# Pooled attention layer followed by a top-two mixture of experts

A Trainium2 kernel in raw Bass, and a series of changes to it. Each change is traced through the code, then its result is given.

With `D` 256, `S` 1024 and eight batches, the kernel treats 8192 tokens as `NT` = 64 tiles of 128 rows and runs one program per engine, ordered only by semaphores. Tokens are normalised, routed, and scattered as fp16 halves into `sorted_dram`; 71 tiles of 256 sorted rows then pass through gather transposes, gate and up matmuls, `silu_hi`, `hidden` and `copy_out` into `y_dram`. In the tail, gpsimd gathers each tile's two expert rows into `YG`, the scalar engine runs `first_expert` and `gate`, the vector engine runs `ffn` and `result`, and the tensor engine fills `psAtt` from `XC` and `WE`. The sync engine loads `XR` and `XC` and stores `OB`, four slots each. Counts such as `s_f`, `s_o` and `s_ofree` begin with a credit, so that the first tiles can use the slots before any release.

## The inputs

The reference program's inputs, by name, type and shape:

~~~text
L0_attn_hidden_states: float32 [8, 1024, 256]
L0_attn_Wq: float32 [256, 256]
L0_attn_bq: float32 [256]
L0_attn_Wqa: float32 [256, 16]
L0_attn_bqa: float32 [16]
L0_attn_Wk: float32 [256, 256]
L0_attn_bk: float32 [256]
L0_attn_Wka: float32 [256, 16]
L0_attn_bka: float32 [16]
L0_attn_Wt: float32 [256, 256]
L0_attn_bt: float32 [256]
L0_ffn_router_w: float32 [256, 8]
L0_ffn_w1: float32 [8, 256, 512]
L0_ffn_w3: float32 [8, 256, 512]
L0_ffn_w2: float32 [8, 512, 256]
~~~

## The kernel

This version passes the check below. Parts that the changes do not touch are left out, as marked.

~~~python
import concourse.bass as bass
from concourse import mybir
from contextlib import ExitStack
def recurrent_attention_moe(
    nc: bass.Bass,
    x_in: bass.AP,
    Wq_in: bass.AP,
    bq_in: bass.AP,
    Wqa_in: bass.AP,
    bqa_in: bass.AP,
    Wk_in: bass.AP,
    bk_in: bass.AP,
    Wka_in: bass.AP,
    bka_in: bass.AP,
    Wt_in: bass.AP,
    bt_in: bass.AP,
    router_in: bass.AP,
    w1_in: bass.AP,
    w3_in: bass.AP,
    w2_in: bass.AP,
    out: bass.AP,
):
# ... lines 23 to 27 left out
    ALU = mybir.AluOpType
    ACT = mybir.ActivationFunctionType
    X = mybir.AxisListType.X
    ds = bass.ds
    P = 128
    B, S, D = x_in.shape
    H = bqa_in.shape[0]
    DH = D // H
    E, _, F = w1_in.shape
    T = B * S
    NT = T // P
    KC = D // P
    FC = F // P
    BT = 4
    NB = NT // BT
    GB = 4
    NG = B // GB
    BPG = NB // NG
    TPB = S // P
    HP = P // GB
    TS = 256
    SUB = TS // P
    NS = 2 * T // TS + E - 1
    RG = T + TS
    NR = 2 * NG
    BPR = NB // NR
    NTR = NT // NR
    EPS = 1e-5
    SCALE = float(DH) ** -0.5
    XSC = 1024.0
    XSC_LOG = 10
    CH = KC * F
    assert CH == FC * D and NS % 2 == 1 and E == BPG
    NCH = 3 * E
    LOADS = 2 + 1 + 2 * KC + 2 + 2 * GB
    FAR = -3.0e38
    RAW = 6208
    CREDIT = 2
    TQ = 4
    SHARES = ((3, 3), (3, 3), (3, 3), (3, 3))
    SPLITS, at = [], 0
    for shares in SHARES:
        SPLITS.append([range(at, at + shares[0]), range(at + shares[0], at + sum(shares))])
        at += sum(shares)
    assert at == NCH
    x_t = x_in.rearrange("b s d -> (b s) d").rearrange("(n p) d -> p n d", p=P)
    out_t = out.rearrange("b s d -> (b s) d").rearrange("(n p) d -> p n d", p=P)
    xs_dram = nc.dram_tensor("xs_dram", (T, 2 * D), fp16).ap()
    sorted_dram = nc.dram_tensor("sorted_dram", (E * RG, 2 * D), fp16).ap()
    y_dram = nc.dram_tensor("y_dram", (NS * TS, D), fp32).ap()
    y_t = y_dram.rearrange("(n p) d -> p n d", p=P)
    xt_dram = nc.dram_tensor("xt_dram", (T, D), fp32).ap()
    xt_t = xt_dram.rearrange("(n p) d -> p n d", p=P)
    xs_t = xs_dram.rearrange("(n p) d -> p n d", p=P)
    ctx = ExitStack()
    with ctx:
        def sb(name, shape, dt):
            return ctx.enter_context(nc.sbuf_tensor(name, shape, dt))
        def sem(name):
            return ctx.enter_context(nc.semaphore(name))
        WR = sb("weights", [P, (NCH + 1) * 2 * CH], fp16)
        XX = sb("xn_both_ways", [P, 2 * BPG * BT * D], fp32)
        RA = sb("work", [P, RAW], fp32)
        AT = sb("attention_work", [P, 6 * D], fp32)
# ... lines 92 to 107 left out
        sc = sb("sc", [P, 8], fp32)
        gcol = sb("gcol", [P, 2 * BT, 2], u32)
        small = sb("small", [P, 64], fp32)
        small_i = sb("small_i", [P, 16], i32)
        wmax = sb("wmax", [P, 3, E], fp32)
        rowidx = sb("rowidx", [P, NT, 2], u32)
        imp = sb("imp", [P, 2, NT], fp32)
        woff = sb("woff", [P, NS], i32)
# ... lines 116 to 120 left out
        def view(region, at, shape, dt=fp32):
            n = 1
            for s in shape:
                n *= s
            size = {fp16: 2, bf16: 2}.get(dt, 4)
            v = region[:, at:at + n * size // 4]
            if dt != fp32:
                v = v.bitcast(dt)
            if len(shape) == 1:
                return v
            names = "abcd"[:len(shape)]
            kw = {c: s for c, s in zip(names[1:], shape[1:])}
            return v.rearrange("p (" + " ".join(names) + ") -> p " + " ".join(names), **kw)
        def weight_view(chunk):
            return WR[:, (chunk + 1) * 2 * CH:(chunk + 2) * 2 * CH].bitcast(fp32)
        XN = view(XX, 0, [BPG * BT, D])
        XNf = view(XX, 0, [BPG * BT * D])
        XT = view(XX, BPG * BT * D, [BPG * BT * KC * P])
        itemp = view(XX, BPG * BT * D, [NS], i32)
        XTt = view(XX, BPG * BT * D, [BPG * BT, D])
        XT4 = view(XX, BPG * BT * D, [BPG * BT, KC, P])
        PR = view(AT, 0, [S])
        PT = view(AT, 0, [TPB, P])
        WA = view(AT, S, [KC, GB, HP])
        pxn = view(AT, S, [D])
        A = view(AT, S + D, [KC, P])
        pxT = view(AT, S + D, [KC, P])
        SQ = [view(AT, q * CH // 2, [CH], bf16) for q in range(2)]
        assert S == CH == 4 * D
        BW = BT * D
        XS = [view(RA, q * BW, [BT, 2, D], fp16) for q in range(2)]
        XTB = [view(RA, 2 * BW + q * BW, [BT, KC, P]) for q in range(2)]
        EJ = E * NTR
        IN_BLOCKS = NR - 2
        at_routing = [AT if part == IN_BLOCKS else RA[:, 2 * BW:4 * BW] for part in range(NR)]
        route = [([view(reg, n * EJ, [E, NTR]) for n in range(7)],
                  [view(reg, n * EJ, [EJ]) for n in range(7)],
                  [view(reg, 7 * EJ + n * NTR, [NTR]) for n in range(4)],
                  [view(reg, 7 * EJ + (4 + n) * NTR, [NTR], i32) for n in range(2)],
                  view(reg, 8 * EJ, [EJ], bf16)) for reg in at_routing]
        tb = [view(RA, 2 * BW + 9 * EJ + n * NS, [NS]) for n in range(3)]
        assert 6 * NTR <= EJ and 9 * EJ + 3 * NS <= 2 * BW and 9 * EJ <= 6 * D and 2 * EJ <= 512
        o = 4 * BW
        SC = [view(RA, o + q * BW, [BT, 2 * D], fp16) for q in range(2)]
        stats = [view(RA, o + 2 * BW + 32 * q, [BT, 6]) for q in range(2)]
        meanvar = [view(RA, o + 2 * BW + 32 * q + 24, [BT, 2]) for q in range(2)]
        assert o + 2 * BW + 64 <= RAW
        GX = [[view(XX, (2 * q + s) * D, [2, KC, P], fp16) for s in range(SUB)] for q in range(2)]
        GXf = [view(XX, 2 * q * D, [SUB, 2 * D], fp16) for q in range(2)]
        XG = [view(XX, 4 * D + q * 2 * TS, [2, KC, TS], fp16) for q in range(2)]
        o = 4 * D + 4 * TS
        assert SUB == 2
        SG = view(XX, o, [FC, TS])
        HH = [view(XX, o + (1 + q) * FC * TS, [2, FC, TS], fp16) for q in range(2)]
        oy = o + 3 * FC * TS
        YB = [view(XX, oy + q * SUB * D, [SUB, D]) for q in range(2)]
        ot = oy + 2 * SUB * D
        YG = [[view(XX, (2 * q + c) * D, [D]) for c in range(2)] for q in range(TQ)]
        assert 2 * TQ * D <= 4 * D + 4 * TS
        XR = [view(XX, ot + q * D, [D]) for q in range(TQ)]
        OB = [view(XX, ot + (4 + q) * D, [D]) for q in range(TQ)]
        SF = [view(XX, ot + (8 + q) * D, [D]) for q in range(TQ)]
        XC = [view(XX, ot + (12 + q) * D, [KC, P]) for q in range(TQ)]
        of = ot + 16 * D
        assert of >= BPG * BT * D
        BE = view(XX, of, [B, D])
        Wt = view(XX, of + B * D, [KC, D])
        WTP = [view(XX, of + (B + 2 + 2 * q) * D, [KC, D]) for q in range(2)]
        brow = view(XX, of + (B + 6) * D, [2, D])
        bqrep = view(XX, of + (B + 8) * D, [KC, P])
        assert of + (B + 9) * D <= 2 * BPG * BT * D
        WE = view(RA, 0, [B, KC, D])
        assert B * KC * D <= 4 * BW
        FF = [view(RA, 4 * BW + q * D, [D]) for q in range(TQ)]
        assert TQ * D <= 2 * BW
        PS = ctx.enter_context(nc.psum_tensor("PS", [P, 8, 512], fp32))
        psT = [PS[:, 2 * q:2 * q + 2, :].rearrange("p b (u t) -> p (b u) t", t=P) for q in range(2)]
        psTf = [PS[:, 2 * q:2 * q + 2, :].rearrange("p b n -> p (b n)") for q in range(2)]
        psS = PS[:, 4:6, :]
        psX = PS[:, 7, :]
        logits_at = 7 * 512 - (NR - 1) * NTR * E
        assert logits_at >= 6 * 512
        psL = PS[:, :, :].rearrange("p b n -> p (b n)")[:, logits_at:logits_at + NT * E].rearrange(
            "p (n e) -> p n e", e=E)
        bank = [5 if part == IN_BLOCKS else 2 for part in range(NR)]
        psRank = [PS[:, n, 0:EJ] for n in bank]
        psCnt = [PS[:, n, EJ:2 * EJ] for n in bank]
        psGU = [PS[:, f, :].rearrange("p (m t) -> p m t", m=2) for f in range(FC)]
        psXG = PS[:, 4:6, :].bitcast(fp16).rearrange("p b (c t) -> p b c t", t=TS)
        psY = PS[:, 6:8, :].rearrange("p b (s d) -> p b s d", d=D)
        psNorm = [PS[:, 4 + q, :] for q in range(2)]
        psAtt = [PS[:, q, 0:D] for q in range(TQ)]
        psEff = [PS[:, q, :].rearrange("p (c n) -> p c n", c=KC) for q in range(2)]
        psBe = [PS[:, 2 + q, 0:D] for q in range(2)]
        s_cl = sem("constants_loaded")
        s_cm = sem("constants_made")
        s_pc = sem("pool_chain")
        s_dc = sem("vector_chain")
        s_ac = sem("scalar_chain")
        s_turn = sem("pool_turn")
        s_vturn = sem("vector_turn")
        s_x = [sem(f"x_loaded{q}") for q in range(2)]
        s_var = sem("variance_ready")
        s_std = sem("std_ready")
# ... lines 225 to 270 left out
        s_hl = sem("hidden_lo_ready")
        s_y = sem("expert_out_done")
        s_yb = sem("expert_out_copied")
        s_yst = sem("expert_out_stored")
        s_yfree = sem("expert_out_free")
        s_wtp = sem("out_weights_scaled")
        s_eff = sem("out_weights_folded")
        s_we = sem("out_weights_ready")
        s_tc = sem("tail_column_ready")
        s_tl = sem("out_weights_loaded")
        s_bq = sem("query_bias_spread")
        s_fa = sem("first_expert_weighted")
        s_tg = [sem(f"tail_gathered{q}") for q in range(TQ)]
        s_tx = [sem(f"tail_x_loaded{q}") for q in range(TQ)]
        s_xtst = sem("xnT_stored")
        s_s = sem("attention_out_done")
        s_f = sem("ffn_out_ready")
        s_sf = sem("gate_ready")
        s_o = sem("out_ready")
        s_ost = [sem(f"out_stored{q}") for q in range(TQ)]
        s_ofree = sem("out_free")
        block = ctx.enter_context(nc.Block())
        class Chain:
            def __init__(self, eng, s):
                self.eng, self.s, self.n, self.off = eng, s, 0, None
            def __call__(self, ins):
                ins.then_inc(self.s, 1)
                self.n += 1
                self.eng.wait_ge(self.s, self.n if self.off is None else self.off + self.n)
            def enter(self, turn, steps):
                self.off, self.steps, self.at = turn * steps, steps, self.n
            def leave(self, turns):
                assert self.n - self.at == self.steps, (self.n - self.at, self.steps)
                self.n, self.off = self.at + self.steps * turns, None
        @block.sync
        def _(sp):
            def load_constants():
# ... lines 308 to 317 left out
                for m, src in enumerate((bqa_in, bka_in)):
                    for b in range(GB):
                        sp.dma_start(sbias[HP * b:HP * b + H, m:m + 1],
                                     src.rearrange("(n a) -> n a", a=1)).then_inc(s_cl, 16)
            def rows(ap, n, tiles=BT):
                return ap[:, n * tiles:(n + 1) * tiles, :] if isinstance(n, int) else ap[:, ds(n * tiles, tiles), :]
            def load_block(m, grp, q):
                sp.dma_start(rows(XN, m), rows(x_t, m + grp * BPG)).then_inc(s_x[q], 16)
            def store_block(i, grp, q, more):
                m = i * 2 + q
                sp.wait_ge(s_lo, m + (grp * BPG + 1))
                sp.dma_start(rows(xs_t, m + grp * BPG), XS[q].rearrange("p u c d -> p u (c d)")
                             ).then_inc(s_xsst[q], 16)
                if more:
                    load_block(m + 3, grp, 1 - q)
                sp.wait_ge(s_xsst[q], i * 16 + (grp * (BPG // 2) * 16 + 16))
                sp.sem_inc(s_xsfree, 1)
            def store_blocks(grp):
                sp.wait_ge(s_x[0], grp * (BPG // 2) * 16 + 16)
                load_block(2, grp, 0)
                with sp.Fori(0, BPG // 2 - 2) as i:
                    for q in range(2):
                        store_block(i, grp, q, True)
                store_block(BPG // 2 - 2, grp, 0, True)
                store_block(BPG // 2 - 2, grp, 1, False)
                for q in range(2):
                    store_block(BPG // 2 - 1, grp, q, False)
            def load_halves(i, q, first=False):
                if not first:
                    sp.wait_ge(s_sct[q], i * (2 * BT * 16))
                sp.dma_start(SC[q], rows(xs_t, i * 2 + q)).then_inc(s_scl[q], 16)
# ... lines 349 to 351 left out
            def store_transposes(grp):
                sp.wait_ge(s_xtb, BPG * (grp + 1))
                with sp.Fori(0, BPG // 2) as i:
                    sp.dma_start(xt_t[:, ds(i * (2 * BT) + grp * BPG * BT, 2 * BT), :], XTt[:, ds(i * (2 * BT), 2 * BT), :]
                                 ).then_inc(s_xtst, 16)
# ... lines 357 to 401 left out
            def row_of(t):
                src = rowoff[0:1, t:t + 1] if isinstance(t, int) else rowoff[0:1, ds(t, 1)]
                return sp.value_load(src, min_val=0, max_val=E * RG - TS)
            def load_tile(t, q, first=False):
                row = row_of(t)
                if not first:
                    sp.wait_ge(s_xgt, t - 1)
                sp.dma_start(GXf[q], sorted_dram[ds(row, TS), :].rearrange("(s p) d -> p s d", p=P)
                             ).then_inc(s_g[q], 16)
            def store_tile(t, q):
                sp.wait_ge(s_yb, t + (1 + CREDIT))
                sp.dma_start(rows(y_t, t, SUB), YB[q]).then_inc(s_yst, 16)
                sp.wait_ge(s_yst, t * 16 + 16)
                sp.sem_inc(s_yfree, 1)
            load_tile(0, 0, True)
            load_tile(1, 1, True)
            load_tile(2, 0)
            with sp.Fori(0, (NS - 3) // 2) as i:
                for q in range(2):
                    load_tile(i * 2 + (3 + q), 1 - q)
                    store_tile(i * 2 + q, q)
            for t in range(NS - 3, NS):
                store_tile(t, t % 2)
            def load_tail(j, q):
                at = slice(j, j + 1) if isinstance(j, int) else ds(j, 1)
                sp.dma_start(XR[q], x_t[:, at, :]).then_inc(s_tx[q], 16)
                sp.dma_start(XC[q], xt_t[:, at, :].rearrange("p a (c t) -> p (a c) t", c=KC)).then_inc(s_tx[q], 16)
            def store_tail(i, q):
                j = i * TQ + q
                sp.wait_ge(s_o, j + (1 + TQ))
                at = slice(j, j + 1) if isinstance(j, int) else ds(j, 1)
                sp.dma_start(out_t[:, at, :], OB[q]).then_inc(s_ost[q], 16)
            for q in range(TQ):
                load_tail(q, q)
            with sp.Fori(0, NT // TQ - 1) as i:
                for q in range(TQ):
                    store_tail(i, q)
                    load_tail(i * TQ + (TQ + q), q)
                    sp.wait_ge(s_ost[q], i * 16 + 16)
                    sp.sem_inc(s_ofree, 1)
            for q in range(TQ):
                store_tail(NT // TQ - 1, q)
            for q in range(TQ):
                sp.wait_ge(s_ost[q], NT // TQ * 16)
        @block.gpsimd
        def _(pool):
            ch = Chain(pool, s_pc)
            g = nc.gpsimd
            g.memset(Wqa[:, :, :], 0.0)
            g.memset(Wka[:, :, :], 0.0)
            g.memset(sbias[:, :], 0.0).then_inc(s_cm, 1)
            g.memset(identf[:, :], 0.0)
            g.memset(onesb[:, :], 1.0)
            g.memset(zerosh[:, :], 0.0)
            g.memset(notfirst[:, :], 1.0)
            g.iota(itemp, pattern=[[1, NS]], base=0, channel_multiplier=0)
# ... lines 458 to 463 left out
            g.affine_select(out=notfirst[:, :], in_=notfirst[:, :], compare_op=ALU.not_equal, fill=0.0, base=0,
                            pattern=[[1, NTR]], channel_multiplier=0)
            ch(g.affine_select(out=before[:, :], in_=onesb[:, :], compare_op=ALU.is_gt, fill=0.0,
                               base=0, pattern=[[1, P]], channel_multiplier=-1))
            ch(g.affine_select(out=headmask[:, :, :], in_=headmask[:, :, :], compare_op=ALU.is_ge, fill=0.0,
                               base=0, pattern=[[P, KC], [-DH, HP]], channel_multiplier=1))
            g.affine_select(out=headmask[:, :, :], in_=headmask[:, :, :], compare_op=ALU.is_ge, fill=0.0,
                            base=DH - 1, pattern=[[-P, KC], [DH, HP]], channel_multiplier=-1
                            ).then_inc(s_cm, 1)
            pool.sem_inc(s_xsfree, CREDIT)
            for s in (s_nm, s_nx, s_yb, s_yfree):
                pool.sem_inc(s, CREDIT)
            for s in (s_f, s_ofree, s_o):
                pool.sem_inc(s, TQ)
            def scatter(i, q):
                k = i * 2 + q
                pool.wait_ge(s_scl[q], i * 16 + 16)
                pool.sem_inc(s_turn, 1)
                cols = gcol[:, q * BT:(q + 1) * BT, :]
                g.tensor_copy(cols, rowidx[:, ds(k * BT, BT), :]).then_inc(s_col, 1)
                pool.wait_ge(s_col, k + 1)
                pool.sem_inc(s_turn, 1)
                for u in range(BT):
                    for c in range(2):
                        pool.indirect_dma_start(
                            out=sorted_dram, in_=SC[q][:, u, :], in_offset=None,
                            out_offset=bass.IndirectOffsetOnAxis(ap=gcol[:, q * BT + u, c:c + 1], axis=0)
                        ).then_inc(s_sct[q], 16)
            for part in range(NR):
                pool.wait_ge(s_slots, part + 1)
                with pool.Fori(0, BPR // 2) as i:
                    for q in range(2):
                        scatter(i + part * (BPR // 2), q)
            pool.wait_ge(s_slots, NR + 1)
            pool.wait_ge(s_yst, NS * 16)
            with pool.Fori(0, NT // TQ) as i:
                for q in range(TQ):
                    j = i * TQ + q
                    pool.wait_ge(s_f, j + 1)
                    pool.sem_inc(s_turn, 1)
                    g.tensor_copy(gcol[:, q, :], rowidx[:, ds(j, 1), :]).then_inc(s_tc, 1)
                    pool.wait_ge(s_tc, j + 1)
                    pool.sem_inc(s_turn, 1)
                    for c in range(2):
                        pool.indirect_dma_start(
                            out=YG[q][c], out_offset=None, in_=y_dram,
                            in_offset=bass.IndirectOffsetOnAxis(ap=gcol[:, q, c:c + 1], axis=0)
                        ).then_inc(s_tg[q], 16)
        @block.scalar
        def _(act):
            a = nc.scalar
            ch = Chain(act, s_ac)
            def load_expert(e, q):
                for m, src in enumerate((w1_in, w3_in, w2_in)):
                    of = src[e:e + 1] if isinstance(e, int) else src[ds(e, 1)]
                    of = of.rearrange("a (c p) n -> p (a c) n", p=P)
                    slot = e * 3 + (m + 1)
                    dst = (WR[:, slot * 2 * CH:(slot + 1) * 2 * CH] if isinstance(e, int) else
                           WR[:, ds(slot * (2 * CH), 2 * CH)]).bitcast(fp32)
                    act.dma_start(dst.rearrange("p (c n) -> p c n", c=of.shape[1]), of).then_inc(s_w[q], 16)
            load_expert(0, 0)
# ... lines 525 to 528 left out
            def hi(c):
                k = 1 if c % 3 == 2 else 0
                if c:
                    act.wait_ge(s_wlo, 2 * c - 1)
                for h in range(2):
                    at = c * 2 * CH + h * CH // 2
                    a.activation(WR[:, at:at + CH // 2], weight_view(c)[:, h * CH // 2:(h + 1) * CH // 2],
                                 ACT.Copy, scale=sc[:, k:k + 1]).then_inc(s_whi, 1)
            def attention(n, split, after_probs=lambda: None):
                act.wait_ge(s_A, n + 1)
                a.copy(A.rearrange("p c n -> p (c n)"), psX[:, 0:KC * P]).then_inc(s_Ac, 1)
# ... lines 540 to 542 left out
                a.activation(PR, psS.rearrange("p b n -> p (b n)"), ACT.Exp,
                             bias=small[:, 4:5], scale=SCALE, accum_out=small[:, 5:6]).then_inc(s_ex, 1)
                after_probs()
                act.wait_ge(s_pt, n + 1)
# ... lines 547 to 551 left out
            def root(n, q):
                act.wait_ge(s_var, n + 1)
                a.activation(small[:, 24 + 8 * q:24 + 8 * q + BT], small[:, 16 + 8 * q:16 + 8 * q + BT],
                             ACT.Sqrt).then_inc(s_std, 1)
            def keep(m, grp, q):
                act.wait_ge(s_tr, m + (grp * BPG + 1))
                if grp and isinstance(m, int) and m == 0:
                    act.wait_ge(s_xtst, grp * (BPG // 2) * 16)
                dst = XT[:, m * BW:(m + 1) * BW] if isinstance(m, int) else XT[:, ds(m * BW, BW)]
                a.activation(dst, psTf[q], ACT.Copy, scale=1.0 / XSC)
                a.activation(XTB[q].rearrange("p u c t -> p (u c t)"), psTf[q], ACT.Copy, scale=1.0 / XSC
                             ).then_inc(s_xtb, 1)
            def block_steps(i, grp, q, prefetch=False, first=False, more=True):
                m = i * 2 + q
                n = m + grp * BPG
                def square(w):
                    if grp:
                        return
                    if w == 0:
                        act.wait_ge(s_w[q], i * (16 * 3) + 16 * 3)
                    act.wait_ge(s_nm, m * 3 + (w + 1))
                    slot = m * 3 + (w + 1)
                    raw = (WR[:, slot * 2 * CH:(slot + 1) * 2 * CH] if isinstance(m, int) else
                           WR[:, ds(slot * (2 * CH), 2 * CH)]).bitcast(fp32)
                    a.activation(SQ[(3 * q + w) % 2], raw, ACT.Square).then_inc(s_sq, 1)
                act.wait_ge(s_xn, n + 1)
                act.wait_ge(s_xsfree, n + 1)
                src = XN[:, m * BT:(m + 1) * BT, :] if isinstance(m, int) else XN[:, ds(m * BT, BT), :]
                a.activation(XS[q][:, :, 0, :], src, ACT.Copy, scale=XSC).then_inc(s_hi, 1)
                square(0)
                if more:
# ... lines 583 to 589 left out
            def blocks(grp):
                for q in range(2):
                    block_steps(0, grp, q, prefetch=not grp, first=not q)
                with act.Fori(0, BPG // 2 - 2) as i:
                    for q in range(2):
                        block_steps(i + 1, grp, q, prefetch=not grp)
                for q in range(2):
                    block_steps(BPG // 2 - 1, grp, q, more=not q)
                keep(BPG - 1, grp, 1)
            def choice_weights():
                act.wait_ge(s_choice, NR)
                a.activation(imp[:, 1, :], imp[:, 1, :], ACT.Exp).then_inc(s_choice, 1)
# ... lines 602 to 613 left out
            attention(3, SPLITS[3], choice_weights)
            act.preload_act_table(ACT.Silu)
            def copy_gather(t, q):
                act.wait_ge(s_xgt, t + 1)
                a.copy(XG[q].rearrange("p c k t -> p (c k t)"), psXG[:, q, :, :].rearrange("p c t -> p (c t)")
                       ).then_inc(s_xg, 1)
            def silu_hi(t, q):
                for h in range(2):
                    act.wait_ge(s_gu, t * 2 + (h + 1))
                    if not (isinstance(t, int) and t == 0):
                        act.wait_ge(s_hl, t * 2 + (h - 1))
                    a.activation(SG[:, 2 * h:2 * h + 2, :], PS[:, 2 * h:2 * h + 2, 0:TS], ACT.Silu,
                                 scale=sc[:, 2:3]).then_inc(s_sg, 1)
                for h in range(2):
                    act.wait_ge(s_h, t * 2 + (h + 1))
                    a.copy(HH[q][:, 0, 2 * h:2 * h + 2, :], SG[:, 2 * h:2 * h + 2, :]).then_inc(s_hh, 1)
            def copy_out(t, q):
                act.wait_ge(s_y, t + 1)
                act.wait_ge(s_yfree, t + 1)
                a.activation(YB[q].rearrange("p s d -> p (s d)"), psY[:, q, :, :].rearrange("p s d -> p (s d)"),
                             ACT.Copy, scale=sc[:, 7:8]).then_inc(s_yb, 1)
            copy_gather(0, 0)
            copy_gather(1, 1)
            silu_hi(0, 0)
            with act.Fori(0, (NS - 3) // 2) as i:
                for q in range(2):
                    t = i * 2 + 1 + q
                    copy_gather(t + 1, q)
                    silu_hi(t, 1 - q)
                    copy_out(t - 1, q)
            t = NS - 2
            copy_gather(t + 1, 0)
            silu_hi(t, 1)
            copy_out(t - 1, 0)
            silu_hi(t + 1, 0)
            copy_out(t, 1)
            copy_out(t + 1, 0)
            def first_expert(j, i, q):
                act.wait_ge(s_tg[q], i * 32 + 32)
                w = imp[:, 0, j:j + 1] if isinstance(j, int) else imp[:, 0, ds(j, 1)]
                a.activation(FF[q], YG[q][0], ACT.Copy, scale=w).then_inc(s_fa, 1)
            def gate(j, q):
                act.wait_ge(s_f, j + (1 + TQ))
                a.activation(SF[q], FF[q], ACT.Silu).then_inc(s_sf, 1)
            def step(i, q, more=True):
                j = i * TQ + q
                if more:
                    first_expert(j + 1, i + (q + 1) // TQ, (q + 1) % TQ)
                gate(j, q)
            first_expert(0, 0, 0)
            with act.Fori(0, NT // TQ - 1) as i:
                for q in range(TQ):
                    step(i, q)
            for q in range(TQ):
                step(NT // TQ - 1, q, more=q < TQ - 1)
        @block.vector
        def _(dve):
            v = nc.vector
            ch = Chain(dve, s_dc)
            wqa4 = Wqa[:, :, :].rearrange("p c (a h) -> p c a h", a=1).broadcast_to([P, KC, GB, HP])
            wka4 = Wka[:, :, :].rearrange("p c (a h) -> p c a h", a=1).broadcast_to([P, KC, GB, HP])
            def lo(c):
                k = 1 if c % 3 == 2 else 0
                for h in range(2):
                    dve.wait_ge(s_whi, 2 * c + 1 + h)
                    if c and not h:
                        dve.wait_ge(s_wlo, 2 * c)
                    at = c * 2 * CH + h * CH // 2
                    v.scalar_tensor_tensor(WR[:, at + CH:at + CH + CH // 2],
                                           weight_view(c)[:, h * CH // 2:(h + 1) * CH // 2], sc[:, k:k + 1],
                                           WR[:, at:at + CH // 2], ALU.mult, ALU.subtract).then_inc(s_wlo, 1)
            def attention(n, during_scores, during_sums):
                grp, k = n // 2, n % 2
                if not k:
                    v.tensor_copy(WA, wqa4).then_inc(s_wa, 1)
                else:
                    v.tensor_tensor(WA, wka4, pooled[:, 0, :, grp * GB:(grp + 1) * GB].rearrange("p c (b a) -> p c b a", a=1)
                                    .broadcast_to([P, KC, GB, HP]), ALU.mult).then_inc(s_wa, 1)
# ... lines 692 to 697 left out
                ch(v.tensor_tensor(small[:, 6:7], small[:, 6:7], small[:, 7:8], ALU.subtract))
                v.tensor_scalar(small[:, 4:5], small[:, 6:7], SCALE, None, ALU.mult).then_inc(s_mx, 1)
                dve.wait_ge(s_ex, n + 1)
                ch(v.reciprocal(small[:, 5:6], small[:, 5:6]))
                during_sums()
                dve.wait_ge(s_px, n + 1)
                v.tensor_scalar(pxn, psX[:, 0:D], small[:, 5:6], None, ALU.mult).then_inc(s_pxn, 1)
                dve.wait_ge(s_pv, n + 1)
                pv = psTf[1][:, 0:KC * P].rearrange("p (c b h) -> p c b h", c=KC, b=GB)
# ... lines 707 to 721 left out
            def rows(m):
                return [XNf[:, (m * BT + u) * D:(m * BT + u + 1) * D] if isinstance(m, int) else
                        XNf[:, ds(m * BW + u * D, D)] for u in range(BT)]
            def statistics(m, grp, q, nth):
                dve.wait_ge(s_x[q], nth * 16 + (grp * (BPG // 2) * 16 + 16))
                dve.sem_inc(s_vturn, 1)
                for u, row in enumerate(rows(m)):
                    last = v.bn_stats(stats[q][:, u, :], row)
                ch(last)
                dve.sem_inc(s_vturn, 1)
                for u in range(BT):
                    last = v.bn_aggr(meanvar[q][:, u, :], stats[q][:, u, :])
                ch(last)
                v.tensor_scalar(small[:, 16 + 8 * q:16 + 8 * q + BT], meanvar[q][:, :, 1], EPS, None,
                                ALU.add).then_inc(s_var, 1)
            def norm(m, q, w):
                dve.wait_ge(s_nm, m * 3 + (w + 1 + CREDIT))
                dst = wmax[:, w, m:m + 1] if isinstance(m, int) else wmax[:, w, ds(m, 1)]
                v.reduce_max(dst, psNorm[(3 * q + w) % 2][:, 0:F if w < 2 else D], X).then_inc(s_nx, 1)
            def block_steps(i, grp, q, more=True, first=False):
                m = i * 2 + q
                n = m + grp * BPG
# ... lines 744 to 802 left out
            def split(chunks):
                for c in chunks:
                    lo(c)
# ... lines 806 to 808 left out
            resets = notfirst[:, :].rearrange("p (a j) -> p a j", a=1).broadcast_to([P, E, NTR])
            def over_e(ap):
                return ap.rearrange("p e j -> p j e")
            def each_e(ap):
                return ap.rearrange("p (a j) -> p a j", a=1).broadcast_to([P, E, NTR])
            def logits(part):
                dve.wait_ge(s_rt, BPG * (part // 2 + 1) if part != IN_BLOCKS else BPR * (part + 1))
                ch(v.tensor_copy(route[part][0][0], psL[:, part * NTR:(part + 1) * NTR, :].rearrange("p j e -> p e j")))
            def choices(part):
                (L, eq, cand, oh1, oh2, cum, cnt), rf, rc, rci, chosen = route[part]
                own = slice(part * NTR, (part + 1) * NTR)
                def choose(top, oh):
                    ch(v.reduce_max(top, over_e(L), X))
                    ch(v.tensor_tensor(eq, L, each_e(top), ALU.is_equal))
                    ch(v.scalar_tensor_tensor(cand, eq, -float(E), experts, ALU.mult, ALU.add))
                    ch(v.tensor_reduce(rc[2], over_e(cand), X, ALU.min))
                    ch(v.tensor_scalar(rc[2], rc[2], float(E), None, ALU.add))
                    ch(v.tensor_tensor(oh, experts, each_e(rc[2]), ALU.is_equal))
# ... lines 827 to 852 left out
            def choice_weights():
                dve.wait_ge(s_choice, NR + 1)
                ch(v.tensor_scalar(imp[:, 0, :], imp[:, 1, :], 1.0, None, ALU.add))
                ch(v.reciprocal(imp[:, 0, :], imp[:, 0, :]))
                ch(v.tensor_tensor(imp[:, 1, :], imp[:, 0, :], imp[:, 1, :], ALU.mult))
# ... lines 858 to 897 left out
            for b in range(B + 1):
                if b < B:
                    for c in range(KC):
                        last = v.tensor_scalar(WTP[b % 2][:, c, :], Wt[:, c, :], pooled[:, 1, c, b:b + 1], None,
                                               ALU.mult)
                    last.then_inc(s_wtp, 1)
                if b:
                    dve.wait_ge(s_eff, b)
                    v.tensor_tensor(WE[:, b - 1], psEff[(b - 1) % 2], Wq[:, :, :], ALU.add)
                    v.tensor_tensor(BE[:, b - 1, :], psBe[(b - 1) % 2], brow[:, 0, :], ALU.add).then_inc(s_we, 1)
            shift, steps = small[:, 16:24], small[:, 24:24 + E - 1]
            of_y, past, beyond = (view(AT, n * 2 * NT, [2 * NT]) for n in range(3))
            both = rowidx[:, :, :].rearrange("p j c -> p (j c)")
            ch(v.tensor_copy(past, both.bitcast(i32)))
            ch(v.tensor_scalar(of_y, past, shift[:, 0:1], None, ALU.add))
            for e in range(1, E):
                ch(v.tensor_scalar(beyond, past, float(e * RG), steps[:, e - 1:e], ALU.is_ge, ALU.mult))
                ch(v.tensor_tensor(of_y, of_y, beyond, ALU.add))
            ch(v.tensor_copy(past.bitcast(i32), of_y))
# ... lines 917 to 919 left out
            def hidden(t, q):
                for h in range(2):
                    dve.wait_ge(s_sg, t * 2 + (h + 1))
                    v.scalar_tensor_tensor(SG[:, 2 * h:2 * h + 2, :], PS[:, 2 * h:2 * h + 2, TS:2 * TS],
                                           sc[:, 6:7], SG[:, 2 * h:2 * h + 2, :], ALU.mult, ALU.mult
                                           ).then_inc(s_h, 1)
                for h in range(2):
                    dve.wait_ge(s_hh, t * 2 + (h + 1))
                    v.tensor_tensor(HH[q][:, 1, 2 * h:2 * h + 2, :], SG[:, 2 * h:2 * h + 2, :],
                                    HH[q][:, 0, 2 * h:2 * h + 2, :], ALU.subtract).then_inc(s_hl, 1)
            with dve.Fori(0, NS // 2) as i:
                hidden(i * 2, 0)
                hidden(i * 2 + 1, 1)
            hidden(NS - 1, 0)
            def batch(b, more=True):
                def ffn(u):
                    j = b * TPB + u
                    q = u % TQ
                    w = imp[:, 1, j:j + 1] if isinstance(j, int) else imp[:, 1, ds(j, 1)]
                    dve.wait_ge(s_fa, j + 1)
                    v.scalar_tensor_tensor(FF[q], YG[q][1], w, FF[q], ALU.mult, ALU.add).then_inc(s_f, 1)
                def result(u):
                    j = b * TPB + u
                    q = u % TQ
                    dve.wait_ge(s_s, j + 1)
                    dve.wait_ge(s_ofree, j + 1)
                    bias = BE[:, b, :] if isinstance(b, int) else BE[:, ds(b, 1), :].rearrange("p a n -> p (a n)")
                    ch(v.tensor_tensor(OB[q], psAtt[q], bias, ALU.add))
                    dve.wait_ge(s_sf, j + 1)
                    ch(v.tensor_tensor(OB[q], OB[q], SF[q], ALU.mult))
                    dve.wait_ge(s_tx[q], b * (32 * TPB // TQ) + (32 * (u // TQ) + 32))
                    v.tensor_tensor(OB[q], OB[q], XR[q], ALU.add).then_inc(s_o, 1)
                if isinstance(b, int) and b == 0:
                    return ffn(0)
                for u in range(TPB):
                    if more or u < TPB - 1:
                        ffn(u + 1)
                    result(u)
            batch(0)
            with dve.Fori(0, B - 1) as b:
                ch.enter(b, 2 * TPB)
                batch(b)
            ch.leave(B - 1)
            batch(B - 1, more=False)
        @block.tensor
        def _(pe):
# ... lines 966 to 974 left out
            def attention(n, after_scores=lambda: None):
                grp, k = n // 2, n % 2
                W, WT = ((Wq, WqT), (Wk, WkT))[k]
# ... lines 978 to 1018 left out
            def transpose(n, q):
                pe.wait_ge(s_lo, n + 1)
                for u in range(BT):
                    for kc in range(KC):
                        for hl in range(2):
                            last = t_.matmul(psT[q][:, u * KC + kc, :], XS[q][:, u, hl, kc * P:(kc + 1) * P],
                                             identh[:, :], start=hl == 0, stop=hl == 1)
                last.then_inc(s_tr, 1)
            def norms(m, q, ws):
                for w in ws:
                    r = (3 * q + w) % 2
                    width, parts = (F, KC) if w < 2 else (D, FC)
                    pe.wait_ge(s_sq, m * 3 + (w + 1))
                    pe.wait_ge(s_nx, m * 3 + (w + 1))
                    for c in range(parts):
                        last = t_.matmul(psNorm[r][:, 0:width], onesb[:, :], SQ[r][:, c * width:(c + 1) * width],
                                         start=c == 0, stop=c == parts - 1)
                    last.then_inc(s_nm, 1)
            def router(n, q):
                pe.wait_ge(s_xtb, n + 1)
                for u in range(BT):
                    j = n * BT + u
                    dst = psL[:, j, :] if isinstance(j, int) else psL[:, ds(j, 1), :]
                    for kc in range(KC):
                        last = t_.matmul(dst, XTB[q][:, u, kc, :], rw[:, kc, :], start=kc == 0, stop=kc == KC - 1)
                last.then_inc(s_rt, 1)
            def ranks(part):
                chosen = route[part][4]
                pe.wait_ge(s_rank, 2 * part + 1)
                t_.matmul(psRank[part], before[:, :], chosen, start=True, stop=True)
                t_.matmul(psCnt[part], onesb[:, :], chosen, start=True, stop=True).then_inc(s_rank, 1)
            def blocks(grp):
                def step(i, q, first=False):
                    n = i * 2 + (q + grp * BPG)
                    if not grp:
                        norms(n, q, (0,))
                    transpose(n, q)
                    if not grp:
                        norms(n, q, (1,))
                    if not first:
                        router(n - 1, 1 - q)
                    if not grp:
                        norms(n, q, (2,))
# ... lines 1062 to 1097 left out
            WMAX = (E - 1) * 3 * 2 * CH
            def offset(t):
                src = woff[0:1, t:t + 1] if isinstance(t, int) else woff[0:1, ds(t, 1)]
                return pe.value_load(src, min_val=0, max_val=WMAX)
            def transposes(t, q, nth):
                pe.wait_ge(s_g[q], nth * 16 + 16)
                for s in range(SUB):
                    for c in range(2 * KC):
                        last = t_.transpose(psXG[:, q, c, s * P:(s + 1) * P], GX[q][s][:, c // KC, c % KC, :],
                                            identh[:, :])
                last.then_inc(s_xgt, 1)
# ... lines 1109 to 1153 left out
            with pe.Fori(0, B) as b:
                for u in range(TPB):
                    q = u % TQ
                    pe.wait_ge(s_tx[q], b * (32 * TPB // TQ) + (32 * (u // TQ) + 32))
                    pe.wait_ge(s_o, b * TPB + (u + 1))
                    for kc in range(KC):
                        last = t_.matmul(psAtt[q], XC[q][:, kc, :], WE[:, ds(b, 1), kc, :],
                                         start=kc == 0, stop=kc == KC - 1)
                    last.then_inc(s_s, 1)
_INS = ['L0_attn_hidden_states', 'L0_attn_Wq', 'L0_attn_bq', 'L0_attn_Wqa', 'L0_attn_bqa', 'L0_attn_Wk', 'L0_attn_bk',
        'L0_attn_Wka', 'L0_attn_bka', 'L0_attn_Wt', 'L0_attn_bt', 'L0_ffn_router_w', 'L0_ffn_w1', 'L0_ffn_w3',
        'L0_ffn_w2']
def kernel(**inputs):
# ... lines 1167 to 1172 left out
    for name in _INS:
        a = _np.ascontiguousarray(inputs[name])
        arrays[f"in_{name}_dram"] = a
        args.append(nc.dram_tensor(f"in_{name}_dram", a.shape, _mybir.dt.from_np(a.dtype), kind="ExternalInput").ap())
    shape = inputs[_INS[0]].shape
    args.append(nc.dram_tensor("out_0_dram", shape, _mybir.dt.float32, kind="ExternalOutput").ap())
# ... lines 1179 to 1182 left out
~~~

## The check

Each version is built for the chip and then run in the instruction-level simulator with its race detector on. The run must end, and the outputs must be finite and agree with the reference within bounds. A version can fail by a data race (a PSUM bank conflict among them), a semaphore race, a deadlock, NaN or inf, wrong values, a read of memory that it has not written, or a refusal by the build. The simulator fills memory that was never written with NaN and refuses most reads of bytes that still belong to an earlier tile.

## Change 1, to the kernel above

~~~diff
--- before.py
+++ after.py
@@ -431,18 +431,25 @@
                 sp.wait_ge(s_o, j + (1 + TQ))
                 at = slice(j, j + 1) if isinstance(j, int) else ds(j, 1)
                 sp.dma_start(out_t[:, at, :], OB[q]).then_inc(s_ost[q], 16)
+            def step(i, q, last=False):
+                store_tail(i, q)
+                if not last:
+                    load_tail(i * TQ + (TQ + q), q)
+                if not (isinstance(i, int) and i == 0 and q == 0):
+                    sp.wait_ge(s_ost[q - 1], (i if q else i - 1) * 16 + 16)
+                    sp.sem_inc(s_ofree, 1)
             for q in range(TQ):
                 load_tail(q, q)
-            with sp.Fori(0, NT // TQ - 1) as i:
-                for q in range(TQ):
-                    store_tail(i, q)
-                    load_tail(i * TQ + (TQ + q), q)
-                    sp.wait_ge(s_ost[q], i * 16 + 16)
-                    sp.sem_inc(s_ofree, 1)
+            step(0, 0)
+            with sp.Fori(0, NT // TQ - 2) as i:
+                for q in range(1, TQ):
+                    step(i, q)
+                step(i + 1, 0)
+            for q in range(1, TQ):
+                step(NT // TQ - 2, q)
             for q in range(TQ):
-                store_tail(NT // TQ - 1, q)
-            for q in range(TQ):
-                sp.wait_ge(s_ost[q], NT // TQ * 16)
+                step(NT // TQ - 1, q, last=True)
+            sp.wait_ge(s_ost[TQ - 1], NT // TQ * 16)
         @block.gpsimd
         def _(pool):
             ch = Chain(pool, s_pc)
~~~

The output-store loop on the sync engine now waits for each tile's store, and increments `s_ofree`, one step later, after the next tile's store and loads are issued. Two things are to be checked: whether the delayed `s_ofree` increments always let `result` reach the `s_o` count that the next `store_tail` waits for, and whether every store on every `s_ost[q]` is waited for before the kernel ends.

`s_ofree` starts at `TQ` = 4, and `result` waits on it for `j + 1`. Number the 64 steps by tile `j`. Step 0 adds nothing; each later step adds one after its store and loads. When step `j` (1 or more) reaches `sp.wait_ge(s_o, j + (1 + TQ))`, `j - 1` increments have been made, so `s_ofree` stands at `j + 3`. `s_o` also starts at 4, so that wait asks for `result` of tile `j`, which needs `j + 1`, two below the count. Step 0 needs 1 of 4. The delay never withholds the awaited tile.

Each `s_ost[q]` receives 16 stores of 16, 256 in all. A step with `q` of 1 to 3 waits `s_ost[q - 1]` for `i * 16 + 16`, and a step with `q` 0 after the first waits `s_ost[3]` for the preceding round. With `i` = 15 the last steps therefore bring `s_ost[0]`, `s_ost[1]` and `s_ost[2]` to 256, and `sp.wait_ge(s_ost[TQ - 1], NT // TQ * 16)` brings `s_ost[3]` there. Each wait comes before the next store on its semaphore, so no count mixes two stores. `result` of tile `j + 4`, which rewrites tile `j`'s `OB` slot, needs `s_ofree` at `j + 5`, and step `j + 1` brings it there behind the wait for store `j`.

Verdict: it passes the check.

Result: the version passed the check.

## Change 2, on top of change 1

~~~diff
--- before.py
+++ after.py
@@ -64,6 +64,8 @@
     RAW = 6208
     CREDIT = 2
     TQ = 4
+    TY = 8
+    assert TY == TPB == 2 * TQ
     SHARES = ((3, 3), (3, 3), (3, 3), (3, 3))
     SPLITS, at = [], 0
     for shares in SHARES:
@@ -175,8 +177,8 @@
         oy = o + 3 * FC * TS
         YB = [view(XX, oy + q * SUB * D, [SUB, D]) for q in range(2)]
         ot = oy + 2 * SUB * D
-        YG = [[view(XX, (2 * q + c) * D, [D]) for c in range(2)] for q in range(TQ)]
-        assert 2 * TQ * D <= 4 * D + 4 * TS
+        YG = [[view(XX, (2 * q + c) * D, [D]) for c in range(2)] for q in range(TY)]
+        assert 2 * TY * D <= ot
         XR = [view(XX, ot + q * D, [D]) for q in range(TQ)]
         OB = [view(XX, ot + (4 + q) * D, [D]) for q in range(TQ)]
         SF = [view(XX, ot + (8 + q) * D, [D]) for q in range(TQ)]
@@ -280,7 +282,7 @@
         s_tl = sem("out_weights_loaded")
         s_bq = sem("query_bias_spread")
         s_fa = sem("first_expert_weighted")
-        s_tg = [sem(f"tail_gathered{q}") for q in range(TQ)]
+        s_tg = [sem(f"tail_gathered{q}") for q in range(TY)]
         s_tx = [sem(f"tail_x_loaded{q}") for q in range(TQ)]
         s_xtst = sem("xnT_stored")
         s_s = sem("attention_out_done")
@@ -480,8 +482,9 @@
             pool.sem_inc(s_xsfree, CREDIT)
             for s in (s_nm, s_nx, s_yb, s_yfree):
                 pool.sem_inc(s, CREDIT)
-            for s in (s_f, s_ofree, s_o):
+            for s in (s_ofree, s_o):
                 pool.sem_inc(s, TQ)
+            pool.sem_inc(s_f, TY)
             def scatter(i, q):
                 k = i * 2 + q
                 pool.wait_ge(s_scl[q], i * 16 + 16)
@@ -655,24 +658,23 @@
             silu_hi(t + 1, 0)
             copy_out(t, 1)
             copy_out(t + 1, 0)
-            def first_expert(j, i, q):
+            def first_expert(i, q):
+                j = i * TY + q
                 act.wait_ge(s_tg[q], i * 32 + 32)
                 w = imp[:, 0, j:j + 1] if isinstance(j, int) else imp[:, 0, ds(j, 1)]
-                a.activation(FF[q], YG[q][0], ACT.Copy, scale=w).then_inc(s_fa, 1)
-            def gate(j, q):
-                act.wait_ge(s_f, j + (1 + TQ))
-                a.activation(SF[q], FF[q], ACT.Silu).then_inc(s_sf, 1)
-            def step(i, q, more=True):
-                j = i * TQ + q
-                if more:
-                    first_expert(j + 1, i + (q + 1) // TQ, (q + 1) % TQ)
-                gate(j, q)
-            first_expert(0, 0, 0)
-            with act.Fori(0, NT // TQ - 1) as i:
-                for q in range(TQ):
-                    step(i, q)
-            for q in range(TQ):
-                step(NT // TQ - 1, q, more=q < TQ - 1)
+                a.activation(FF[q % TQ], YG[q][0], ACT.Copy, scale=w).then_inc(s_fa, 1)
+            def gate(i, q):
+                act.wait_ge(s_f, i * TY + (q + 1 + TY))
+                a.activation(SF[q % TQ], FF[q % TQ], ACT.Silu).then_inc(s_sf, 1)
+            def steps(i, more=True):
+                for q in range(TY):
+                    if more or q < TY - 1:
+                        first_expert(i + (q + 1) // TY, (q + 1) % TY)
+                    gate(i, q)
+            first_expert(0, 0)
+            with act.Fori(0, NT // TY - 1) as i:
+                steps(i)
+            steps(NT // TY - 1, more=False)
         @block.vector
         def _(dve):
             v = nc.vector
@@ -944,7 +946,7 @@
                     q = u % TQ
                     w = imp[:, 1, j:j + 1] if isinstance(j, int) else imp[:, 1, ds(j, 1)]
                     dve.wait_ge(s_fa, j + 1)
-                    v.scalar_tensor_tensor(FF[q], YG[q][1], w, FF[q], ALU.mult, ALU.add).then_inc(s_f, 1)
+                    v.scalar_tensor_tensor(FF[q], YG[u % TY][1], w, FF[q], ALU.mult, ALU.add).then_inc(s_f, 1)
                 def result(u):
                     j = b * TPB + u
                     q = u % TQ
~~~

The tail's gather buffers `YG` and semaphores `s_tg` grow from four slots to eight, with the scalar and vector consumers and the initial `s_f` credit changed to match. Two things are to be checked: whether the larger `YG` overlaps only buffers whose last use precedes the gathers, and whether the gather loop on gpsimd fills each `YG[q]` and raises each `s_tg[q]` that `first_expert` waits for.

`YG` now spans 2 x 8 x 256 = 4096 floats of `XX`, over `GX` (from 0), `XG` (1024), `SG` (2048) and `HH[0]` (3072). The gathers stand behind `pool.wait_ge(s_yst, NS * 16)`, all 71 stores. The last store needs `s_yb` at 73, two credits and 71 `copy_out` calls, and the last `copy_out` needs `s_y`, `expert_out_done`, at 71. The expert phase is over by then, so this place holds.

The gpsimd loop still runs `for q in range(TQ)` and, per tile, waits only `pool.wait_ge(s_f, j + 1)` before rewriting `gcol[:, q, :]`. `s_f` now starts at 8. In trip 1 with `q` 0, `j` is 4 and the threshold 5 is met with no `ffn` done. The `tensor_copy` overwrites `gcol[:, 0, :]` while gpsimd has not waited, directly or through `s_f`, for tile 0's two gathers, which read it and raise `s_tg[0]`. That is a data race.

A second fault lies behind it: nothing raises `s_tg[4]`, so `first_expert(0, 4)` would wait forever. The copy needs no consumer's progress, so it is met first.

Verdict: it fails with a data race.

Result: the version failed with a data race.

~~~text
RaceCondition: Single-core race (core 0)
WRITE(gcol) without proper synchronization with prior op READ(gcol) that updates tail_gathered0 to 16, but this WRITE only waited on tail_gathered0 >= 0.
Prior Instruction I-1169 :  PL DMACopy out=[dt.float32@xn_both_ways_set:[[16384, 128], [1, 256]]] in=[dt.float32@y_dram_set:[[256, 18176], [1, 256]], dt.uint32@gcol_set:[[16, 128], [1, 1]], R[Pool_last_index_1167]] queue=qPoolDynamic mode=Copy oob_is_err=True cce_op=AluOpType.bypass single_packet=False ant_dge_precooked=False  update:S[tail_gathered0]+=16
Current Instruction I-1158 :  PL TensorCopy out=[dt.uint32@gcol_set:[[16, 128], [1, 2]]] in=[dt.uint32@rowidx_set:R[Pool_tmp_1163][[128, 128], [1, 2]]]  update:S[tail_column_ready]++1
~~~

## Change 3, to the kernel above

~~~diff
--- before.py
+++ after.py
@@ -64,6 +64,8 @@
     RAW = 6208
     CREDIT = 2
     TQ = 4
+    TY = 8
+    assert TY == TPB == 2 * TQ
     SHARES = ((3, 3), (3, 3), (3, 3), (3, 3))
     SPLITS, at = [], 0
     for shares in SHARES:
@@ -175,8 +177,8 @@
         oy = o + 3 * FC * TS
         YB = [view(XX, oy + q * SUB * D, [SUB, D]) for q in range(2)]
         ot = oy + 2 * SUB * D
-        YG = [[view(XX, (2 * q + c) * D, [D]) for c in range(2)] for q in range(TQ)]
-        assert 2 * TQ * D <= 4 * D + 4 * TS
+        YG = [[view(XX, (2 * q + c) * D, [D]) for c in range(2)] for q in range(TY)]
+        assert 2 * TY * D <= ot
         XR = [view(XX, ot + q * D, [D]) for q in range(TQ)]
         OB = [view(XX, ot + (4 + q) * D, [D]) for q in range(TQ)]
         SF = [view(XX, ot + (8 + q) * D, [D]) for q in range(TQ)]
@@ -280,7 +282,7 @@
         s_tl = sem("out_weights_loaded")
         s_bq = sem("query_bias_spread")
         s_fa = sem("first_expert_weighted")
-        s_tg = [sem(f"tail_gathered{q}") for q in range(TQ)]
+        s_tg = [sem(f"tail_gathered{q}") for q in range(TY)]
         s_tx = [sem(f"tail_x_loaded{q}") for q in range(TQ)]
         s_xtst = sem("xnT_stored")
         s_s = sem("attention_out_done")
@@ -473,8 +475,9 @@
             pool.sem_inc(s_xsfree, CREDIT)
             for s in (s_nm, s_nx, s_yb, s_yfree):
                 pool.sem_inc(s, CREDIT)
-            for s in (s_f, s_ofree, s_o):
+            for s in (s_ofree, s_o):
                 pool.sem_inc(s, TQ)
+            pool.sem_inc(s_f, TY)
             def scatter(i, q):
                 k = i * 2 + q
                 pool.wait_ge(s_scl[q], i * 16 + 16)
@@ -496,19 +499,22 @@
                         scatter(i + part * (BPR // 2), q)
             pool.wait_ge(s_slots, NR + 1)
             pool.wait_ge(s_yst, NS * 16)
-            with pool.Fori(0, NT // TQ) as i:
-                for q in range(TQ):
-                    j = i * TQ + q
-                    pool.wait_ge(s_f, j + 1)
+            with pool.Fori(0, NT // TY) as i:
+                for h in range(2):
+                    pool.wait_ge(s_f, i * TY + (h * TQ + 4))
                     pool.sem_inc(s_turn, 1)
-                    g.tensor_copy(gcol[:, q, :], rowidx[:, ds(j, 1), :]).then_inc(s_tc, 1)
-                    pool.wait_ge(s_tc, j + 1)
+                    g.tensor_copy(gcol[:, h * TQ:(h + 1) * TQ, :], rowidx[:, ds(i * TY + h * TQ, TQ), :]).then_inc(s_tc, 1)
+                    pool.wait_ge(s_tc, i * 2 + (h + 1))
                     pool.sem_inc(s_turn, 1)
-                    for c in range(2):
-                        pool.indirect_dma_start(
-                            out=YG[q][c], out_offset=None, in_=y_dram,
-                            in_offset=bass.IndirectOffsetOnAxis(ap=gcol[:, q, c:c + 1], axis=0)
-                        ).then_inc(s_tg[q], 16)
+                    for u in range(TQ):
+                        q = h * TQ + u
+                        pool.wait_ge(s_f, i * TY + (q + 1))
+                        pool.sem_inc(s_turn, 1)
+                        for c in range(2):
+                            pool.indirect_dma_start(
+                                out=YG[q][c], out_offset=None, in_=y_dram,
+                                in_offset=bass.IndirectOffsetOnAxis(ap=gcol[:, q, c:c + 1], axis=0)
+                            ).then_inc(s_tg[q], 16)
         @block.scalar
         def _(act):
             a = nc.scalar
@@ -648,24 +654,23 @@
             silu_hi(t + 1, 0)
             copy_out(t, 1)
             copy_out(t + 1, 0)
-            def first_expert(j, i, q):
+            def first_expert(i, q):
+                j = i * TY + q
                 act.wait_ge(s_tg[q], i * 32 + 32)
                 w = imp[:, 0, j:j + 1] if isinstance(j, int) else imp[:, 0, ds(j, 1)]
-                a.activation(FF[q], YG[q][0], ACT.Copy, scale=w).then_inc(s_fa, 1)
-            def gate(j, q):
-                act.wait_ge(s_f, j + (1 + TQ))
-                a.activation(SF[q], FF[q], ACT.Silu).then_inc(s_sf, 1)
-            def step(i, q, more=True):
-                j = i * TQ + q
-                if more:
-                    first_expert(j + 1, i + (q + 1) // TQ, (q + 1) % TQ)
-                gate(j, q)
-            first_expert(0, 0, 0)
-            with act.Fori(0, NT // TQ - 1) as i:
-                for q in range(TQ):
-                    step(i, q)
-            for q in range(TQ):
-                step(NT // TQ - 1, q, more=q < TQ - 1)
+                a.activation(FF[q % TQ], YG[q][0], ACT.Copy, scale=w).then_inc(s_fa, 1)
+            def gate(i, q):
+                act.wait_ge(s_f, i * TY + (q + 1 + TY))
+                a.activation(SF[q % TQ], FF[q % TQ], ACT.Silu).then_inc(s_sf, 1)
+            def steps(i, more=True):
+                for q in range(TY):
+                    if more or q < TY - 1:
+                        first_expert(i + (q + 1) // TY, (q + 1) % TY)
+                    gate(i, q)
+            first_expert(0, 0)
+            with act.Fori(0, NT // TY - 1) as i:
+                steps(i)
+            steps(NT // TY - 1, more=False)
         @block.vector
         def _(dve):
             v = nc.vector
@@ -937,7 +942,7 @@
                     q = u % TQ
                     w = imp[:, 1, j:j + 1] if isinstance(j, int) else imp[:, 1, ds(j, 1)]
                     dve.wait_ge(s_fa, j + 1)
-                    v.scalar_tensor_tensor(FF[q], YG[q][1], w, FF[q], ALU.mult, ALU.add).then_inc(s_f, 1)
+                    v.scalar_tensor_tensor(FF[q], YG[u % TY][1], w, FF[q], ALU.mult, ALU.add).then_inc(s_f, 1)
                 def result(u):
                     j = b * TPB + u
                     q = u % TQ
~~~

The tail's gathers use eight `YG` slots instead of four, and gpsimd copies their row indices into `gcol` four tiles at a time. Two things are to be checked: whether the `s_f` wait before each `gcol` copy ensures that earlier gathers have finished with that half, and whether the larger `YG` overlaps only buffers whose last use is ordered before the gathers by the `s_yst` wait.

`s_f` starts at `TY` = 8 and gains one per `ffn`. Before copying half `h` in trip `i`, gpsimd waits for `i * TY + (h * TQ + 4)`. For `h` 0 that is 8i - 4 `ffn` calls, through tile 8i - 5; that half last served tiles 8i - 8 to 8i - 5. For `h` 1 it is 8i calls, and that half last served tiles 8i - 4 to 8i - 1. Each `ffn` waits `s_fa`, which `first_expert` raises behind `act.wait_ge(s_tg[q], i * 32 + 32)`, the full count of both gathers. So a half is rewritten only after its gathers have landed. In trip 0 the earlier readers of `gcol` are the scatters, whose rows the expert tiles have read back before the `s_yst` wait in front of the loop is met. The wait `i * TY + (q + 1)` likewise places tile 8(i - 1) + q's `ffn`, the reader of `YG[u % TY][1]`, before that slot's refill.

`YG` covers floats 0 to 4095 of `XX`: `GX`, `XG`, `SG` and `HH[0]`; `YB` begins at 5120. The gathers follow `s_yst` at 71 x 16 = 1136. Store 70 needs 71 `copy_out` calls, and the last of them needs `s_y`, `expert_out_done`, at 71, so all four buffers have served their last expert tile.

Verdict: it passes the check.

Result: the version passed the check.

## Change 4, on top of change 3

~~~diff
--- before.py
+++ after.py
@@ -433,18 +433,25 @@
                 sp.wait_ge(s_o, j + (1 + TQ))
                 at = slice(j, j + 1) if isinstance(j, int) else ds(j, 1)
                 sp.dma_start(out_t[:, at, :], OB[q]).then_inc(s_ost[q], 16)
+            def step(i, q, last=False):
+                store_tail(i, q)
+                if not last:
+                    load_tail(i * TQ + (TQ + q), q)
+                if not (isinstance(i, int) and i == 0 and q == 0):
+                    sp.wait_ge(s_ost[q - 1], (i if q else i - 1) * 16 + 16)
+                    sp.sem_inc(s_ofree, 1)
             for q in range(TQ):
                 load_tail(q, q)
-            with sp.Fori(0, NT // TQ - 1) as i:
-                for q in range(TQ):
-                    store_tail(i, q)
-                    load_tail(i * TQ + (TQ + q), q)
-                    sp.wait_ge(s_ost[q], i * 16 + 16)
-                    sp.sem_inc(s_ofree, 1)
+            step(0, 0)
+            with sp.Fori(0, NT // TQ - 2) as i:
+                for q in range(1, TQ):
+                    step(i, q)
+                step(i + 1, 0)
+            for q in range(1, TQ):
+                step(NT // TQ - 2, q)
             for q in range(TQ):
-                store_tail(NT // TQ - 1, q)
-            for q in range(TQ):
-                sp.wait_ge(s_ost[q], NT // TQ * 16)
+                step(NT // TQ - 1, q, last=True)
+            sp.wait_ge(s_ost[TQ - 1], NT // TQ * 16)
         @block.gpsimd
         def _(pool):
             ch = Chain(pool, s_pc)
~~~

The sync engine's tail loop now issues a tile's store and next loads before it waits for the preceding tile's store and increments `s_ofree`. Two things are to be checked: whether each `s_ofree` increment follows completion of the store from the `OB` slot it releases, and whether `result` can always obtain enough `s_ofree` credit to produce the tile that `store_tail` awaits.

Step `j`, from 1 on, waits `s_ost[q - 1]` for the store of tile `j - 1` and only then runs `sp.sem_inc(s_ofree, 1)`; index -1 selects `s_ost[3]`. The Trainium skill's page "DMA: Bandwidth & Descriptors" states that only the full 16 means a transfer has landed. The next store on that semaphore comes three steps later, so the threshold counts one outstanding store. `result` of tile `j + 4` rewrites tile `j`'s `OB` slot and needs `s_ofree` at `j + 5`. Beyond the credit of 4 that is `j + 1` increments, the last made in step `j + 1` behind store `j`.

When `store_tail` waits for tile `j`, 1 or more, steps 1 to `j - 1` have added `j - 1`, so the count is `j + 3` against the `j + 1` that `result` needs; tile 0 needs 1 of the credit of 4. The earlier `load_tail` is covered too: `s_o` for tile `j` is raised by the add that reads `XR[q]`, and that `result` waited `s_s` from the matmuls reading `XC[q]`. The loads for tile `j + 4` are therefore issued without needing the delayed credit, and the tensor engine gets its `s_tx[q]`.

Verdict: it passes the check.

Result: the version passed the check.

## Change 5, on top of change 4

~~~diff
--- before.py
+++ after.py
@@ -949,7 +949,7 @@
                     q = u % TQ
                     w = imp[:, 1, j:j + 1] if isinstance(j, int) else imp[:, 1, ds(j, 1)]
                     dve.wait_ge(s_fa, j + 1)
-                    v.scalar_tensor_tensor(FF[q], YG[u % TY][1], w, FF[q], ALU.mult, ALU.add).then_inc(s_f, 1)
+                    v.scalar_tensor_tensor(FF[q], YG[q][1], w, FF[q], ALU.mult, ALU.add).then_inc(s_f, 1)
                 def result(u):
                     j = b * TPB + u
                     q = u % TQ
~~~

The vector engine's `ffn` now selects the second expert's gathered rows with `q`, which is `u % TQ`, in place of `u % TY`. Two things are to be checked: whether `YG[q][1]` holds the rows gathered for tile `j` at every `u` of a batch, and whether the `s_f` count that gpsimd awaits before refilling a `YG` slot follows every read of that slot.

Trip `i` on gpsimd fills `YG[q][0]` and `YG[q][1]` with tile 8i + q, for `q` 0 to 7. `ffn` now reads `YG[q][1]` with `q = u % TQ`. For `u` 0 to 3, and for `u` 8, the first tile of the next batch, this is the tile's own slot. For `u` 4 to 7 it is slot `u - 4`, so tile 4 takes the second-expert rows of tile 0. The first place fails.

Tile 8's gather into `YG[0][1]` comes in trip 1. Before it gpsimd waits `s_f` for 8 + 4 = 12 at the `gcol` copy and for 9 at the slot. With the credit of 8, the stronger wait covers four `ffn` calls, tiles 0 to 3. Tile 4's `ffn` is the fifth call, issued after `result(2)` on the vector engine, and it now reads `YG[0][1]`. Nothing orders that read before the refill, so the gather's write to floats 256 to 511 of `XX` races with it.

The wrong rows are a fault of their own, but values are compared only once outputs exist, and the race is met while the tail runs.

Verdict: it fails with a data race.

Result: the version failed with a data race.

~~~text
RaceCondition: Single-core race (core 0)
WRITE(xn_both_ways) without proper synchronization with prior op READ(xn_both_ways) which is DVE instruction #948, but this WRITE is only synchronized with DVE instructions through #944. The current op is SDMA packets on SWDGE queue 0 (qPoolDynamic) engines 0,1,2,3,4,5,6,7,8,9,10,11,12,13,14,15 (#145 on engine 0).
[cut]
~~~

## Change 6, on top of change 4

~~~diff
--- before.py
+++ after.py
@@ -482,9 +482,8 @@
             pool.sem_inc(s_xsfree, CREDIT)
             for s in (s_nm, s_nx, s_yb, s_yfree):
                 pool.sem_inc(s, CREDIT)
-            for s in (s_ofree, s_o):
+            for s in (s_f, s_ofree, s_o):
                 pool.sem_inc(s, TQ)
-            pool.sem_inc(s_f, TY)
             def scatter(i, q):
                 k = i * 2 + q
                 pool.wait_ge(s_scl[q], i * 16 + 16)
~~~

The initial credit that gpsimd gives `s_f` becomes `TQ` instead of `TY`, while the waits on `s_f` keep their thresholds. Two things are to be checked: whether gpsimd's `s_f` waits still let it issue the gathers that `ffn` needs for further progress, and whether `gate` can reach its threshold of `i * TY + (q + 1 + TY)` from the `ffn` calls able to run before it.

`s_f` now starts at 4. In trip 0 with `h` 0, gpsimd waits for 4 and then for 1 to 4, all met, so the gathers of tiles 0 to 3 are issued. For `h` 1 it waits for 8, which needs four `ffn` calls. The first `ffn` calls do not lack rows.

The scalar engine runs `first_expert(0, 0)`, `first_expert(0, 1)`, then `gate(0, 0)`, whose threshold is 0 + (0 + 1 + 8) = 9, five `ffn` calls above the credit. `s_fa` stands at 2. The vector engine runs `ffn` for tiles 0 and 1, taking `s_f` to 6, and enters `result(0)`, where `dve.wait_ge(s_sf, j + 1)` needs 1.

Only `gate` raises `s_sf`, and `gate(0, 0)` needs three more `ffn` calls. The next of them, `ffn(2)`, stands behind `result(0)` and needs `s_fa` at 3, which comes behind `gate(0, 0)`. The circle is closed. gpsimd stays at 6 of 8, the sync engine at `s_o` 4 of 5, and the tensor engine at `s_tx[0]` 32 of 64, since tile 4's loads follow tile 0's store. The kernel deadlocks.

Verdict: it deadlocks.

Result: the version deadlocked.

~~~text
DeadlockException: Deadlock detected!
simulate(): machine quiescent with 7 timeline(s) still parked — deadlock:
  Core 0: DVE waits for ACT, ACT waits for DVE.
  The program has branches, so an instruction said to be still to come may never run.
  Core 0: DVE is stuck at I-3488 (TensorTensor, kernel.py:960): gate_ready (Sem189) is 0 and must be >= 1. ACT I-1914 (Activation, kernel.py:670) would add 1, but ACT is stuck at it; 15 more instructions would add to it.
  Core 0: ACT is stuck at I-1914 (Activation, kernel.py:670): ffn_out_ready (Sem188) is 6 and must be >= 9. DVE I-3462 (TensorScalarPtr, kernel.py:951) adds 1 on each pass of its loop, and DVE is stuck in that loop at I-3488; 14 more instructions would add to it.
[cut]
~~~

## Change 7, to the kernel above

~~~diff
--- before.py
+++ after.py
@@ -191,8 +191,9 @@
         assert of + (B + 9) * D <= 2 * BPG * BT * D
         WE = view(RA, 0, [B, KC, D])
         assert B * KC * D <= 4 * BW
-        FF = [view(RA, 4 * BW + q * D, [D]) for q in range(TQ)]
-        assert TQ * D <= 2 * BW
+        XC = [view(RA, 4 * BW + q * D, [KC, P]) for q in range(TQ)]
+        FF = [view(RA, 4 * BW + (TQ + q) * D, [D]) for q in range(TQ)]
+        assert 2 * TQ * D <= 2 * BW
         PS = ctx.enter_context(nc.psum_tensor("PS", [P, 8, 512], fp32))
         psT = [PS[:, 2 * q:2 * q + 2, :].rearrange("p b (u t) -> p (b u) t", t=P) for q in range(2)]
         psTf = [PS[:, 2 * q:2 * q + 2, :].rearrange("p b n -> p (b n)") for q in range(2)]
@@ -209,6 +210,7 @@
         psXG = PS[:, 4:6, :].bitcast(fp16).rearrange("p b (c t) -> p b c t", t=TS)
         psY = PS[:, 6:8, :].rearrange("p b (s d) -> p b s d", d=D)
         psNorm = [PS[:, 4 + q, :] for q in range(2)]
+        psC = [PS[:, 4 + q, 0:D].rearrange("p (c t) -> p c t", c=KC) for q in range(TQ)]
         psAtt = [PS[:, q, 0:D] for q in range(TQ)]
         psEff = [PS[:, q, :].rearrange("p (c n) -> p c n", c=KC) for q in range(2)]
         psBe = [PS[:, 2 + q, 0:D] for q in range(2)]
~~~

The tail's `XC` buffers move from `XX` into `RA` at `4 * BW`, `FF` shifts up behind them, and an unused PSUM view `psC` is added. Two things are to be checked: whether every scatter reading `SC` has finished before `load_tail` writes the new `XC`, and whether `XC` and `FF` stay disjoint from each other and from `WE` while all three are live.

`SC[0]` occupies floats 4096 to 5119 of `RA`, exactly where the four `XC` slots now lie. A scatter reads `SC` and writes rows of `sorted_dram`; the 71 `load_tile` calls read those rows back, a dependency that the passing kernel already orders and the diff leaves as it stands. The scattered rows number 2 x 8192, which is 64 tiles of 256, and `NS` adds one partial tile for each further expert, so every scattered row lies in some tile. A row has landed only once its DMA has read its source. `load_tail` comes after every `load_tile` in the sync program and after `sp.wait_ge(s_yst, t * 16 + 16)` has reached 1136, so the scatters have finished with `SC`.

`WE` takes 8 x 2 x 256 = 4096 floats from 0. `XC` takes 4096 to 5119, `FF` takes 5120 to 6143, and `stats` begins at 6144; the assertion compares 2048 with 2048. `FF`, now over `SC[1]`, is first written behind `s_tg[0]`, whose gathers follow `s_yst` at 1136. Refills of `XC[q]` still follow `s_o`, hence the matmuls counted in `s_s`. `psC` names banks 4 to 7 and issues no instruction.

Verdict: it passes the check.

Result: the version passed the check.
